# A change to a kernel

A Trainium2 kernel in Tile for eight cores. Each change is traced through the code before it is run; then its result is given, and at the end why.

## The inputs

From the reference program:

~~~python
kernel_name = 'mk_adaln_d1_jaxref_r2_3463e7'
~~~

The reference program's inputs, by name, type and shape, before any split over the cores:

~~~text
L0_attn_x: bfloat16 [4, 2048, 512]
L0_attn_Wq: bfloat16 [512, 512]
L0_attn_bq: bfloat16 [512]
L0_attn_Wk: bfloat16 [512, 512]
L0_attn_bk: bfloat16 [512]
L0_attn_Wv: bfloat16 [512, 512]
L0_attn_bv: bfloat16 [512]
L0_attn_Wo: bfloat16 [512, 512]
L0_attn_bo: bfloat16 [512]
L0_ffn_Wg: bfloat16 [512, 16]
L0_ffn_bg: bfloat16 [16]
L0_ffn_W1: bfloat16 [16, 512, 2048]
L0_ffn_b1: bfloat16 [16, 2048]
L0_ffn_W2: bfloat16 [16, 2048, 512]
L0_ffn_b2: bfloat16 [16, 512]
L0_c: bfloat16 [4, 512]
L0_wmod: bfloat16 [512, 3072]
~~~

## The kernel

This version passes the check below.

~~~python
import concourse.bass as bass
from concourse import mybir
from concourse.bass import IndirectOffsetOnAxis
BF = mybir.dt.bfloat16
F32 = mybir.dt.float32
I32 = mybir.dt.int32
U32 = mybir.dt.uint32
ALU = mybir.AluOpType
ACTF = mybir.ActivationFunctionType
AX = mybir.AxisListType
GROUPS = [list(range(8))]
ROW = 259
SCALE = 1.0 / 32 ** 0.5
EPS = 1e-5
ALL = ("core_a", "core_b", "hbm")
def input_shard_spec():
    return {
        "L0_wmod": (None, ALL),
        "L0_attn_Wk": (None, ALL),
        "L0_attn_Wo": (ALL, None),
        "L0_ffn_W1": (ALL, None, None),
        "L0_ffn_b1": (ALL, None),
        "L0_ffn_W2": (ALL, None, None),
        "L0_ffn_b2": (ALL, None),
    }
def kernel(tc, ins, outs):
    nc = tc.nc
    V, S, G, T, SY = nc.vector, nc.scalar, nc.gpsimd, nc.tensor, nc.sync
    x4 = ins["L0_attn_x"]
    xflat = x4.rearrange("b l d -> (b l) d")
    out = outs[0].rearrange("b l d -> (b l) d")
    pid = nc.partition_id()
    xg = nc.dram_tensor("xg", [8192, ROW], I32)
    def after(later, earlier, why):
        tc.add_manual_dep(
            later.ins, earlier.ins.name,
            mybir.DependencyInfo(mybir.DependencyClass.Sync, mybir.DependencyReason.DATA), reason=why)
    with (
        tc.sbuf_pool(name="const", bufs=1) as cp,
        tc.sbuf_pool(name="wts", bufs=1) as wp,
        tc.psum_pool(name="ps", bufs=1) as ps,
    ):
        att = tc.sbuf_pool(name="att", bufs=2)
        kp = att.__enter__()
        S.preload_act_table_set("natural_log_exp_and_others")
        def early(shape, dt, name):
            return kp.tile(shape, dt, name=name, bufs=1)
        def tp_ps(shape, dt=BF):
            return ps.tile(shape, dt, name="tp", tag="tp", bufs=2)
        def mm_ps(shape, dt=F32):
            return ps.tile(shape, dt, name="mm", tag="mm", bufs=3)
        def sm_ps(shape, dt=F32):
            return ps.tile(shape, dt, name="sm", tag="sm", bufs=2)
        def load(eng, shape, name, src, dt=BF, pool=None):
            t = early(shape, dt, name) if pool is None else pool.tile(shape, dt, name=name)
            eng.dma_start(out=t[:], in_=src)
            return t
        c_sb = load(SY, [4, 512], "c_sb", ins["L0_c"][:, :])
        wm = load(S, [128, 4, 384], "wm", ins["L0_wmod"].rearrange("(t p) f -> p t f", p=128))
        vr = early([40, 128], BF, "vr")
        SY.dma_start(out=vr[32:36, :], in_=ins["L0_attn_bq"].rearrange("(t p) -> t p", p=128))
        SY.dma_start(out=vr[36:40, :], in_=ins["L0_attn_bv"].rearrange("(t p) -> t p", p=128))
        SY.dma_start(out=vr[0:32, :], in_=ins["L0_ffn_b1"].rearrange("e (t p) -> (e t) p", p=128))
        Wko = load(S, [128, 4, 64], "Wko", ins["L0_attn_Wk"].rearrange("(t p) d -> p t d", p=128))
        Wq = load(S, [128, 4, 512], "Wq", ins["L0_attn_Wq"].rearrange("(t p) d -> p t d", p=128))
        Woo = load(SY, [64, 512], "Woo", ins["L0_attn_Wo"][:, :])
        xt = early([128, 8, 512], BF, "xt")
        xv = xflat.rearrange("(j k p) d -> p j k d", k=8, p=128)
        def load_x(lo, hi, dep=None):
            d = SY.dma_start(out=xt[:, lo:hi, :], in_=xv[:, lo:hi, bass.ds(pid, 1), :])
            if dep is not None:
                after(d, dep, "the second half comes behind the modulation")
        load_x(0, 2)
        S_sb = load(SY, [64, 512], "S_sb", x4.rearrange("b (n s) d -> (b n) s d", s=128)[:, 0, :])
        Wv = load(SY, [128, 4, 512], "Wv", ins["L0_attn_Wv"].rearrange("(t p) d -> p t d", p=128))
        load_x(2, 4)
        bo4 = early([4, 512], BF, "bo4")
        Wg = cp.tile([128, 4, 16], BF, name="Wg")
        bg4 = early([4, 16], BF, "bg4")
        b2r = cp.tile([1, 2, 512], BF, name="b2r")
        def late_loads(dep):
            load_x(4, 8, dep)
            SY.dma_start(out=bo4[:], in_=ins["L0_attn_bo"].rearrange("(o d) -> o d", o=1).to_broadcast([4, 512]))
            SY.dma_start(out=Wg[:], in_=ins["L0_ffn_Wg"].rearrange("(t p) e -> p t e", p=128))
            SY.dma_start(out=bg4[:], in_=ins["L0_ffn_bg"].rearrange("(o d) -> o d", o=1).to_broadcast([4, 16]))
            SY.dma_start(out=b2r[:], in_=ins["L0_ffn_b2"].rearrange("(o e) d -> o e d", o=1))
        W1s = [wp.tile([128, 4, 2048], BF, name="W1_%d" % e, bufs=1) for e in range(2)]
        W2s = [wp.tile([128, 16, 512], BF, name="W2_%d" % e, bufs=1) for e in range(2)]
        def load_w1(e, dep):
            for t in range(4):
                d = SY.dma_start(out=W1s[e][:, t, :], in_=ins["L0_ffn_W1"][e, t * 128:(t + 1) * 128, :])
                after(d, dep, "weights come behind the attention's loads")
        def load_w2(e, dep):
            for t in range(4):
                d = SY.dma_start(
                    out=W2s[e][:, t * 4:(t + 1) * 4, :],
                    in_=ins["L0_ffn_W2"][e, t * 512:(t + 1) * 512, :].rearrange("(t p) d -> p t d", p=128))
                after(d, dep, "weights come behind the attention's loads")
        def band(t, pat, lo, width, cm):
            G.affine_select(out=t, in_=t, pattern=pat, compare_op=ALU.is_ge, fill=0.0, base=lo, channel_multiplier=cm)
            G.affine_select(out=t, in_=t, pattern=[[-st, n] for st, n in pat], compare_op=ALU.is_ge, fill=0.0,
                            base=width - 1 - lo, channel_multiplier=-cm)
        ident = cp.tile([128, 128], BF, name="ident")
        identf = cp.tile([128, 128], F32, name="identf")
        with tc.high_priority():
            for one in (ident, identf):
                G.memset(one[:], 1.0)
                G.affine_select(out=one[:], in_=one[:], pattern=[[-1, 128]], compare_op=ALU.is_equal,
                                fill=0.0, base=0, channel_multiplier=1)
        warm = early([128, 512], BF, "warm")
        V.memset(warm[:], 0.0)
        wps = ps.tile([128, 512], F32, name="warmps", tag="ix", bufs=1)
        for i in range(6):
            T.matmul(wps[:], lhsT=warm[:, 0:128], rhs=warm[:], start=True, stop=True)
        triu = cp.tile([128, 128], BF, name="triu")
        G.memset(triu[:], 1.0)
        G.affine_select(out=triu[:], in_=triu[:], pattern=[[1, 128]], compare_op=ALU.is_gt,
                        fill=0.0, base=0, channel_multiplier=-1)
        ones = cp.tile([128, 128], BF, name="ones")
        G.memset(ones[:], 1.0)
        epsb = cp.tile([128, 1], F32, name="epsb")
        G.memset(epsb[:], EPS)
        zer = cp.tile([128, 64], F32, name="zer")
        G.memset(zer[:], 0.0)
        iota_i = cp.tile([128, 128], I32, name="iota_i")
        G.iota(iota_i[:], pattern=[[1, 128]], base=0, channel_multiplier=0)
        selT = cp.tile([4, 4, 128], BF, name="selT")
        G.tensor_copy(selT[:], ident[0:4, 0:4].unsqueeze(2).to_broadcast([4, 4, 128]))
        bsel = cp.tile([4, 64], BF, name="bsel")
        G.memset(bsel[:], 1.0)
        band(bsel[:], [[1, 64]], 0, 16, -16)
        moff = cp.tile([4, 64], BF, name="moff")
        G.tensor_scalar(moff[:], bsel[:], -1.0, 1e30, op0=ALU.add, op1=ALU.mult)
        pid2 = cp.tile([128, 2], I32, name="pid2")
        V.tensor_copy(pid2[:], iota_i[:, bass.ds(pid * 2, 2)])
        own = cp.tile([64, 8, 1], BF, name="own")
        V.tensor_copy(own[:], ident[0:64, 0:64].rearrange("p (j k) -> p j k", k=8)[:, :, bass.ds(pid, 1)])
        selh = cp.tile([64, 8, 128], BF, name="selh")
        prow_i = cp.tile([128, 1], I32, name="prow_i")
        G.iota(prow_i[:], pattern=[[0, 1]], base=1, channel_multiplier=1)
        prow = cp.tile([128, 1], F32, name="prow")
        G.tensor_copy(prow[:], prow_i[:])
        blkf = cp.tile([128, 64], BF, name="blkf")
        G.tensor_copy(blkf[:], iota_i[:, 0:64])
        shift = cp.tile([32, 4, 128], BF, name="shift")
        G.memset(shift[:], 1.0)
        G.affine_select(out=shift[:], in_=shift[:], pattern=[[-32, 4], [1, 128]], compare_op=ALU.is_equal,
                        fill=0.0, base=0, channel_multiplier=-1)
        ET = mybir.EngineType
        order = tc.manual_schedule(engines={ET.PE, ET.DVE, ET.Activation, ET.Pool})
        order.__enter__()
        def rstd_of(dst, var, n, P=128):
            lnv = kp.tile([P, n], F32, name="lnv%d" % n, bufs=4)
            S.activation(lnv[:], var, ACTF.Ln, bias=epsb[0:P, :])
            S.activation(dst, lnv[:], ACTF.Exp, scale=-0.5)
        Mb = early([128, 8, 5, 64], BF, "Mb")
        Nb = early([128, 8, 5, 64], BF, "Nb")
        Mloc = early([128, 5, 64], BF, "Mloc")
        Nloc = early([128, 5, 64], BF, "Nloc")
        G.memset(Mloc[:, 4, :], 0.0)
        G.memset(Nloc[:, 4, :], 0.0)
        mod = early([4, 8, 384], F32, "mod")
        mymod = early([4, 384], F32, "mymod")
        cc0 = tc.collective(replica_groups=GROUPS, shared_outs=[mod[:], Mb[:], Nb[:]], sems=3)
        cc = cc0.__enter__()
        modf = mod[:].rearrange("p a b -> p (a b)")
        def mrow(i):
            return modf[:, i * 512:(i + 1) * 512]
        cps0 = sm_ps([128, 4, 4], BF)
        for t in range(4):
            T.transpose(cps0[:, t, :], c_sb[:, t * 128:(t + 1) * 128], ident[0:4, 0:4])
        es = early([128, 4, 4], F32, "es")
        S.activation(es[:], cps0[:], ACTF.Exp, scale=-1.0)
        V.tensor_scalar(es[:], es[:], 1.0, None, op0=ALU.add)
        V.reciprocal(es[:], es[:])
        sT = early([128, 4, 4], F32, "sT")
        V.tensor_tensor(sT[:], es[:], cps0[:], op=ALU.mult)
        shi = early([128, 4, 4], BF, "shi")
        V.tensor_copy(shi[:], sT[:])
        slo = early([128, 4, 4], BF, "slo")
        V.tensor_tensor(slo[:], sT[:], shi[:], op=ALU.subtract)
        vps = tp_ps([128, 40])
        T.transpose(vps[:], vr[:], ident[0:40, 0:40])
        vcol = cp.tile([128, 40], F32, name="vcol")
        S.copy(vcol[:], vps[:])
        b4 = cp.tile([128, 8, 4], BF, name="b4")
        V.tensor_copy(b4[:], vcol[:, 32:40].unsqueeze(2).to_broadcast([128, 8, 4]))
        mps = mm_ps([4, 384])
        for i, st in enumerate((shi, slo)):
            for t in range(4):
                T.matmul(mps[:], lhsT=st[:, t, :], rhs=wm[:, t, :], start=(i == 0 and t == 0), stop=(i == 1 and t == 3))
        S.copy(mymod[:], mps[:])
        inc_mod = cc.remote_dma_broadcast_einops(mod[:], mymod[:], remote_sem=cc.sems[0], repeat="R p f -> S p R f")
        def product(dst, full, own, bias, loc, sem):
            p = mm_ps([128, 5, 64])
            for it in range(4):
                for et in range(4):
                    T.matmul(p[:, it, :], lhsT=full[:, et, it * 128:(it + 1) * 128], rhs=own[:, et, :], start=et == 0, stop=et == 3)
            for et in range(4):
                T.matmul(p[0:4, 4, :], lhsT=b4[:, bias + et, :], rhs=own[:, et, :], start=et == 0, stop=et == 3)
            S.copy(loc[:, 0:4, :], p[:, 0:4, :])
            last = S.copy(loc[0:4, 4, :], p[0:4, 4, :])
            return cc.remote_dma_broadcast_einops(
                dst[:].rearrange("p r a b -> p r (a b)"), loc[:].rearrange("p a b -> p (a b)"),
                remote_sem=sem, repeat="R p f -> S p R f"), last
        inc_m, _ = product(Mb, Wq, Wko, 0, Mloc, cc.sems[1])
        wop = tp_ps([128, 4, 64])
        for et in range(4):
            T.transpose(wop[:, et, :], Woo[:, et * 128:(et + 1) * 128], ident[0:64, 0:64])
        WoTo = early([128, 4, 64], BF, "WoTo")
        mvs = early([128, 8, 2], F32, "mvs")
        rs1 = early([128, 8], F32, "rs1")
        xhs = {}
        hT = early([128, 4, 8, 128], BF, "hT")
        def ln1_stats(j):
            st = kp.tile([128, 6], F32, name="st", bufs=4)
            V.bn_stats(st[:], xt[:, j, :])
            V.bn_aggr(mvs[:, j, :], st[:])
        def ln1_xh(j, eng):
            xhs[j] = kp.tile([128, 512], BF, name="xh", bufs=6)
            eng.tensor_scalar(xhs[j][:], xt[:, j, :], mvs[:, j, 0:1], rs1[:, j:j + 1], op0=ALU.subtract, op1=ALU.mult)
        def ln1_t(j):
            p = tp_ps([128, 4, 128])
            for t in range(4):
                T.transpose(p[:, t, :], xhs[j][:, t * 128:(t + 1) * 128], ident[:])
            return p
        def ln1_h(j, eng, p=None):
            b = j // 2
            p = ln1_t(j) if p is None else p
            for t in range(4):
                sc, bi = ca1[:, t, b:b + 1], cols[:, 0, t, b:b + 1]
                if eng is S or (eng is None and t < 2):
                    S.activation(hT[:, t, j, :], p[:, t, :], ACTF.Identity, bias=bi, scale=sc)
                else:
                    V.tensor_scalar(hT[:, t, j, :], p[:, t, :], sc, bi, op0=ALU.mult, op1=ALU.add)
        cols = cp.tile([128, 4, 4, 4], F32, name="cols")
        ca1 = cp.tile([128, 4, 4], F32, name="ca1")
        cb1 = cp.tile([128, 4, 4], F32, name="cb1")
        sbT = cp.tile([128, 4, 4], BF, name="sbT")
        gab = early([4, 512], BF, "gab")
        def mod_cols():
            ps_ = sm_ps([128, 4, 4, 4])
            for k, i in enumerate((0, 1, 3, 4)):
                for t in range(4):
                    T.transpose(ps_[:, k, t, :], modf[:, i * 512 + t * 128:i * 512 + (t + 1) * 128], identf[0:4, 0:4])
            V.tensor_copy(cols[:], ps_[:])
        def pair_rstd(j):
            rstd_of(rs1[:, j:j + 2], mvs[:, j:j + 2, 1], 2)
        ln1_stats(0)
        ln1_stats(1)
        V.tensor_copy(WoTo[:], wop[:])
        stS = kp.tile([64, 6], F32, name="stS")
        V.bn_stats(stS[:], S_sb[:])
        mvS = kp.tile([64, 2], F32, name="mvS")
        V.bn_aggr(mvS[:], stS[:])
        pair_rstd(0)
        rsS = kp.tile([64, 1], F32, name="rsS")
        rstd_of(rsS[:], mvS[:, 1:2], 1, 64)
        ln1_xh(0, V)
        ln1_xh(1, V)
        V.tensor_scalar(S_sb[:], S_sb[:], mvS[:, 0:1], rsS[:], op0=ALU.subtract, op1=ALU.mult)
        inc_n, _ = product(Nb, Wv, WoTo, 4, Nloc, cc.sems[2])
        t0, t1 = ln1_t(0), ln1_t(1)
        ln1_stats(2)
        G.tensor_copy(selh[:], own[:].to_broadcast([64, 8, 128]))
        cc.wait_inc(cc.sems[0], inc_mod, acquire=[mod[:]])
        mod_cols()
        V.tensor_scalar(ca1[:], cols[:, 1, :, :], 1.0, None, op0=ALU.add)
        pS = sm_ps([128, 4, 64], BF)
        for t in range(4):
            T.transpose(pS[:, t, :], S_sb[:, t * 128:(t + 1) * 128], ident[0:64, 0:64])
        ln1_h(0, V, t0)
        ln1_h(1, S, t1)
        hST = early([128, 4, 64], BF, "hST")
        hSf = early([128, 4, 4, 16], F32, "hSf")
        V.tensor_tensor(hSf[:], pS[:].rearrange("p t (b n) -> p t b n", b=4),
                        ca1[:].unsqueeze(3).to_broadcast([128, 4, 4, 16]), op=ALU.mult)
        V.tensor_tensor(hST[:].rearrange("p t (b n) -> p t b n", b=4), hSf[:],
                        cols[:, 0, :, :].unsqueeze(3).to_broadcast([128, 4, 4, 16]), op=ALU.add)
        tab = cp.tile([4, 3, 512], BF, name="tab")
        G.tensor_scalar(tab[:, 0, :], mrow(4), 1.0, None, op0=ALU.add)
        G.tensor_copy(tab[:, 1, :], mrow(3))
        up, dn, ge = (kp.tile([4, 512], F32, name=n, bufs=1) for n in ("gup", "gdn", "gge"))
        G.tensor_scalar(up[:], mrow(5), 0.25, None, op0=ALU.max)
        G.tensor_scalar(dn[:], mrow(5), -0.25, None, op0=ALU.min)
        G.tensor_scalar(ge[:], mrow(5), 0.0, None, op0=ALU.is_ge)
        G.tensor_tensor(up[:], up[:], dn[:], op=ALU.subtract)
        G.tensor_tensor(up[:], up[:], ge[:], op=ALU.mult)
        G.tensor_tensor(tab[:, 2, :], up[:], dn[:], op=ALU.add)
        for i in range(7):
            T.matmul(wps[:], lhsT=warm[:, 0:128], rhs=warm[:], start=True, stop=True)
        cc.wait_inc(cc.sems[1], inc_m, acquire=[Mb[:]])
        M = early([128, 4, 512], BF, "M")
        M4 = M[:].rearrange("p a (r b) -> p a r b", r=8)
        Mv = Mb[:].rearrange("p r a b -> p a r b")
        kbr = early([1, 512], BF, "kbr")
        V.tensor_copy(kbr[:].rearrange("p (r b) -> p r b", r=8), Mb[0:1, :, 4, :])
        S.copy(M4[:, :, 6:8, :], Mv[:, 0:4, 6:8, :])
        got_m = V.tensor_copy(M4[:, :, 0:6, :], Mv[:, 0:4, 0:6, :])
        late_loads(got_m)
        load_w1(0, got_m)
        sg = kp.tile([4, 512], F32, name="sg", bufs=1)
        mg = kp.tile([4, 512], F32, name="mg", bufs=1)
        S.activation(mg[:], mrow(2), ACTF.Abs, scale=2.0)
        kps = sm_ps([128, 4, 2], BF)
        for jt in range(4):
            T.transpose(kps[:, jt, 0:1], kbr[:, jt * 128:(jt + 1) * 128], ident[0:1, 0:1])
        kb = cp.tile([128, 4], F32, name="kb")
        V.tensor_scalar(kb[:], kps[:, :, 0], SCALE, None, op0=ALU.mult)
        qTs = {}
        def q_half(p, b, half, k):
            if half == 0 and k == 0:
                qTs[b] = kp.tile([128, 4, 256], BF, name="qT", bufs=3)
            jt = 2 * half + k
            for it in range(4):
                T.matmul(p[:, k, :], lhsT=M[:, it, jt * 128:(jt + 1) * 128],
                         rhs=hT[:, it, 2 * b:2 * b + 2, :].rearrange("p a s -> p (a s)"), start=it == 0, stop=it == 3)
        def q_out(p, b, half):
            for k in range(2):
                jt = 2 * half + k
                S.activation(qTs[b][:, jt, :], p[:, k, :], ACTF.Identity, bias=kb[:, jt:jt + 1], scale=SCALE)
        def make_q(b, half):
            p = mm_ps([128, 2, 256])
            q_half(p, b, half, 0)
            q_half(p, b, half, 1)
            q_out(p, b, half)
        def softmax_a(sc, P, n, tag):
            nb = kp.tile([P, 1], F32, name="nb" + tag)
            V.tensor_reduce(nb[:], sc, axis=AX.X, op=ALU.max, negate=True)
            sm = kp.tile([P, 1], F32, name="smm" + tag)
            ex = kp.tile([P, n], F32, name="ex" + tag)
            S.activation(ex[:], sc, ACTF.Exp, bias=nb[:], accum_out=sm[:])
            return ex, sm
        def softmax_b(dst, ex, sm):
            V.reciprocal(sm[:], sm[:])
            V.tensor_scalar(dst, ex[:], sm[:], None, op0=ALU.mult)
        qsp = sm_ps([128, 4, 64])
        for jt in range(4):
            for it in range(4):
                T.matmul(qsp[:, jt, :], lhsT=M[:, it, jt * 128:(jt + 1) * 128], rhs=hST[:, it, :], start=it == 0, stop=it == 3)
        ln1_stats(3)
        pair_rstd(2)
        qS = early([128, 4, 64], BF, "qS")
        V.scalar_tensor_tensor(qS[:], qsp[:], SCALE, kb[:].unsqueeze(2).to_broadcast([128, 4, 64]), op0=ALU.mult, op1=ALU.add)
        make_q(0, 0)
        gps = sm_ps([64, 64])
        for it in range(4):
            T.matmul(gps[:], lhsT=qS[:, it, :], rhs=hST[:, it, :], start=it == 0, stop=False)
        T.matmul(gps[:], lhsT=bsel[:], rhs=moff[:], start=False, stop=True)
        ln1_xh(2, V)
        ln1_xh(3, V)
        V.tensor_scalar(sg[:], mrow(2), 0.0, -0.5, op0=ALU.is_ge, op1=ALU.add)
        V.scalar_tensor_tensor(gab[:], mg[:], 0.5, sg[:], op0=ALU.max, op1=ALU.mult)
        ag = early([64, 64], BF, "ag")
        exg, smg = softmax_a(gps[:], 64, 64, "g")
        make_q(0, 1)
        softmax_b(ag[:], exg, smg)
        t2 = ln1_t(2)
        gbcs = []
        def gate_rows(b):
            p = mm_ps([128, 512])
            T.matmul(p[:], lhsT=selT[:, b, :], rhs=gab[:], start=True, stop=True)
            gbc = early([128, 512], BF, "gbc%d" % b)
            if b == 0:
                V.tensor_copy(gbc[:], p[:])
            else:
                S.copy(gbc[:], p[:])
            gbcs.append(gbc)
        t3 = ln1_t(3)
        g8 = mm_ps([64, 512])
        T.matmul(g8[:], lhsT=bsel[:], rhs=gab[:], start=True, stop=True)
        ga8 = early([64, 512], BF, "ga8")
        cc.wait_inc(cc.sems[2], inc_n, acquire=[Nb[:]])
        cc0.__exit__(None, None, None)
        live = [dict() for _ in range(8)]
        def scores(a):
            d = live[a]
            ba, s = divmod(a, 2)
            sc = sm_ps([128, 128])
            for it in range(4):
                T.matmul(sc[:], lhsT=qTs[ba][:, it, s * 128:(s + 1) * 128], rhs=hT[:, it, a, :], start=it == 0, stop=it == 3)
            d["ex"], d["sm"] = softmax_a(sc[:], 128, 128, "a")
        gate_rows(0)
        scores(0)
        rrow = early([4, 512], BF, "rrow")
        V.scalar_tensor_tensor(rrow[:].rearrange("p (r a) -> p r a", r=8), Nb[0:4, :, 4, :], 2.0,
                               bo4[:].rearrange("p (r a) -> p r a", r=8), op0=ALU.mult, op1=ALU.add)
        vsp = mm_ps([64, 512])
        for it in range(4):
            T.matmul(vsp[:], lhsT=hST[:, it, :], rhs=Nb[:, :, it, :], start=it == 0, stop=it == 3)
        S.copy(ga8[:], g8[:])
        agp = sm_ps([64, 64], BF)
        T.transpose(agp[:], ag[:], ident[0:64, 0:64])
        agT = early([64, 64], BF, "agT")
        V.tensor_copy(agT[:], agp[:])
        vS = early([64, 512], BF, "vS")
        S.copy(vS[:], vsp[:])
        ln1_h(2, V, t2)
        ln1_h(3, S, t3)
        R = early([64, 512], BF, "R")
        def head_rows():
            rp8 = mm_ps([64, 512])
            T.matmul(rp8[:], lhsT=bsel[:], rhs=rrow[:], start=True, stop=False)
            T.matmul(rp8[:], lhsT=agT[:], rhs=vS[:], start=False, stop=True)
            V.tensor_tensor(R[:], rp8[:], ga8[:], op=ALU.mult)
        lhi = cp.tile([4, 16], BF, name="lhi")
        llo = cp.tile([4, 16], BF, name="llo")
        WgB = cp.tile([128, 4, 4, 16], BF, name="WgB")
        def second_rows():
            V.tensor_scalar(cb1[:], cols[:, 3, :, :], 1.0, None, op0=ALU.add)
            V.tensor_copy(sbT[:], cols[:, 2, :, :])
            lps = sm_ps([4, 16])
            for it in range(4):
                T.matmul(lps[:], lhsT=sbT[:, it, :], rhs=Wg[:, it, :], start=it == 0, stop=it == 3)
            for b in range(4):
                V.tensor_tensor(WgB[:, b, :, :], Wg[:], cb1[:, :, b:b + 1].to_broadcast([128, 4, 16]), op=ALU.mult)
            lrow = cp.tile([4, 16], F32, name="lrow")
            V.tensor_tensor(lrow[:], lps[:], bg4[:], op=ALU.add)
            V.tensor_copy(lhi[:], lrow[:])
            V.tensor_tensor(llo[:], lrow[:], lhi[:], op=ALU.subtract)
        xr = cp.tile([128, 8, ROW], I32, name="xr")
        Ejs = [cp.tile([128, 8], U32, name="E%d" % j) for j in range(8)]
        mk = cp.tile([128, 2, 64], BF, name="mk")
        cum = cp.tile([128, 2, 65], BF, name="cum")
        G.memset(cum[:], 0.0)
        slots = cp.tile([32, 64], F32, name="slots")
        G.memset(slots[:], 0.0)
        metas = [xr[:, j, 256:259].bitcast(F32) for j in range(8)]
        x1s = [xr[:, j, 0:256].bitcast(BF) for j in range(8)]
        def tick(t):
            a = t if t < 8 else None
            b = t - 1 if 0 <= t - 1 < 8 else None
            c = t - 2 if 0 <= t - 2 < 8 else None
            e = t + 4 if t < 4 else None
            if a is not None:
                d = live[a]
                ba = a // 2
                if a > 0:
                    scores(a)
            if c is not None:
                xh2T = kp.tile([128, 4, 128], BF, name="xh2T")
                p = tp_ps([128, 4, 128])
                for q in range(4):
                    T.transpose(p[:, q, :], live[c]["xh2"][:, q * 128:(q + 1) * 128], ident[:])
                S.copy(xh2T[:], p[:])
            if t in ROUTES:
                route_mask(*ROUTES[t])
            if b is not None:
                st = kp.tile([128, 6], F32, name="st", bufs=4)
                V.bn_stats(st[:], x1s[b])
                V.bn_aggr(metas[b][:, 0:2], st[:])
            if a is not None:
                vp = mm_ps([128, 512])
                for it in range(4):
                    T.matmul(vp[:], lhsT=hT[:, it, a, :], rhs=Nb[:, :, it, :], start=it == 0, stop=it == 3)
                at = kp.tile([128, 128], BF, name="at")
                softmax_b(at[:], d["ex"], d["sm"])
            if b is not None:
                rstd_of(metas[b][:, 1:2], metas[b][:, 1:2], 1)
            if t == 0:
                head_rows()
            if a is not None:
                v = kp.tile([128, 512], BF, name="v")
                V.tensor_tensor(v[:], vp[:], gbcs[ba][:], op=ALU.mult)
            if e is not None:
                ln1_stats(e)
                rstd_of(rs1[:, e:e + 1], mvs[:, e, 1:2], 1)
            if t < 6:
                qp = mm_ps([128, 2, 256])
                q_half(qp, t // 2 + 1, t % 2, 0)
            if c is not None:
                lp = sm_ps([128, 16])
                for q in range(4):
                    T.matmul(lp[:], lhsT=xh2T[:, q, :], rhs=WgB[:, c // 2, q, :], start=q == 0, stop=False)
                T.matmul(lp[:], lhsT=selT[:, c // 2, :], rhs=lhi[:], start=False, stop=False)
                T.matmul(lp[:], lhsT=selT[:, c // 2, :], rhs=llo[:], start=False, stop=True)
            if a is not None:
                p = tp_ps([128, 128])
                T.transpose(p[:], at[:], ident[:])
                atT = kp.tile([128, 128], BF, name="atT")
                S.copy(atT[:], p[:])
            if b is not None:
                live[b]["xh2"] = kp.tile([128, 512], BF, name="xh2", bufs=3)
                V.tensor_scalar(live[b]["xh2"][:], x1s[b], metas[b][:, 0:1], metas[b][:, 1:2], op0=ALU.subtract, op1=ALU.mult)
            if e is not None:
                ln1_xh(e, V)
            if c is not None:
                m8 = kp.tile([128, 8], F32, name="m8")
                i8 = kp.tile([128, 8], U32, name="i8", bufs=3)
                V.max_with_indices(m8[:], i8[:], lp[:])
                nm = kp.tile([128, 1], F32, name="nm")
                V.tensor_scalar(nm[:], m8[:, 0:1], -1.0, None, op0=ALU.mult)
                ex2 = kp.tile([128, 16], F32, name="ex2")
                sm2 = kp.tile([128, 1], F32, name="sm2")
                S.activation(ex2[:], lp[:], ACTF.Exp, bias=nm[:], accum_out=sm2[:])
                live[c]["inc"] = cc.remote_dma_broadcast_einops(
                    Ejs[c][:], i8[:, 0:1], remote_sem=cc.sems[c], repeat="R p f -> S p (R f)")
            if t < 6:
                q_half(qp, t // 2 + 1, t % 2, 1)
                q_out(qp, t // 2 + 1, t % 2)
            if c is not None:
                V.reciprocal(metas[c][:, 2:3], sm2[:])
                live[c]["incx"] = cc.remote_dma_broadcast_einops(
                    xg[c * 1024:(c + 1) * 1024, :], xr[:, c, :], remote_sem=cc.sems[8 + c], repeat="R p f -> S (R p) f")
            if t in ROUTES:
                route_keys(*ROUTES[t])
            if a is not None:
                op = mm_ps([128, 512])
                T.matmul(op[:], lhsT=ident[:], rhs=xt[:, a, :], start=True, stop=False)
                T.matmul(op[:], lhsT=selh[:, a, :], rhs=R[:], start=False, stop=False)
                T.matmul(op[:], lhsT=atT[:], rhs=v[:], start=False, stop=True)
            if e is not None:
                te = ln1_t(e)
            if a is not None:
                S.copy(x1s[a], op[:])
            if e is not None:
                ln1_h(e, None, te)
            if t == 0:
                second_rows()
            if t in (1, 3, 5):
                gate_rows((t + 1) // 2)
            if t - 1 in ROUTES:
                route_slots(*ROUTES[t - 1])
            if t >= 5:
                arrive(t - 5)
        ROUTES = {5: (0, 2), 7: (2, 2), 9: (4, 2), 10: (6, 1), 11: (7, 1)}
        def route_mask(j, n):
            w, bl = 8 * n, slice(8 * j, 8 * (j + n))
            for k in range(n):
                cc.wait_inc(cc.sems[j + k], live[j + k]["inc"], acquire=[Ejs[j + k][:]])
                live[j]["seen"] = V.tensor_tensor(
                    mk[:, :, 8 * (j + k):8 * (j + k + 1)], Ejs[j + k][:].unsqueeze(1).to_broadcast([128, 2, 8]),
                    pid2[:].unsqueeze(2).to_broadcast([128, 2, 8]), op=ALU.is_equal)
            for e in range(2):
                V.tensor_tensor_scan(cum[:, e, 8 * j + 1:8 * j + w + 1], mk[:, e, bl], zer[:, 0:w],
                                     cum[:, e, 8 * j:8 * j + 1], op0=ALU.add, op1=ALU.add)
            rp = ps.tile([128, 2, w], F32, name="rp%d" % n, tag="ix", bufs=1)
            T.matmul(rp[:], lhsT=triu[:], rhs=mk[:, :, bl], start=True, stop=False)
            T.matmul(rp[:], lhsT=ones[:], rhs=cum[:, :, bl], start=False, stop=True)
            live[j]["pos"] = rp
        def route_keys(j, n):
            w, bl = 8 * n, slice(8 * j, 8 * (j + n))
            pos = live[j]["pos"]
            def rt(shape, dt, name):
                return kp.tile(shape, dt, name="%s%d" % (name, n), bufs=1 if n == 2 else 2)
            ok = rt([128, 2, w], F32, "ok")
            V.scalar_tensor_tensor(ok[:], pos[:], 512.0, mk[:, :, bl], op0=ALU.is_lt, op1=ALU.mult)
            k0 = rt([128, w], F32, "k0")
            V.scalar_tensor_tensor(k0[:], pos[:, 0, :], 1.0, ok[:, 0, :], op0=ALU.add, op1=ALU.mult)
            k1 = rt([128, w], F32, "k1")
            V.scalar_tensor_tensor(k1[:], pos[:, 1, :], 513.0, ok[:, 1, :], op0=ALU.add, op1=ALU.mult)
            ki = rt([128, w], I32, "ki")
            V.scalar_tensor_tensor(ki[:], k0[:], -1.0, k1[:], op0=ALU.add, op1=ALU.add)
            hi = rt([128, w], I32, "hi")
            V.tensor_scalar(hi[:], ki[:], 5, None, op0=ALU.arith_shift_right)
            lo = rt([128, w], I32, "lo")
            V.tensor_scalar(lo[:], ki[:], 31, None, op0=ALU.bitwise_and)
            iob = iota_i[:, 0:32].unsqueeze(1).to_broadcast([128, w, 32])
            oh = rt([128, w, 32], BF, "oh")
            V.tensor_tensor(oh[:], hi[:].unsqueeze(2).to_broadcast([128, w, 32]), iob, op=ALU.is_equal)
            Bm = rt([128, w, 2, 32], BF, "Bm")
            S.activation(Bm[:, :, 0, :], oh[:], ACTF.Copy, scale=prow[:])
            A = rt([128, w, 32], BF, "A")
            V.tensor_tensor(A[:], lo[:].unsqueeze(2).to_broadcast([128, w, 32]), iob, op=ALU.is_equal)
            eng = V if n == 1 else G
            eng.tensor_tensor(Bm[:, :, 1, :], oh[:], blkf[:, bl].unsqueeze(2).to_broadcast([128, w, 32]), op=ALU.mult)
            live[j]["A"], live[j]["B"] = A, Bm
        def route_slots(j, n):
            A, Bm = live[j]["A"], live[j]["B"]
            ips = ps.tile([32, 64], F32, name="ips", tag="ix", bufs=1)
            for i in range(8 * n):
                T.matmul(ips[:], lhsT=A[:, i, :], rhs=Bm[:, i, :, :].rearrange("p a h -> p (a h)"), start=i == 0, stop=i == 8 * n - 1)
            V.tensor_tensor(slots[:], slots[:], ips[:], op=ALU.add)
        def arrive(j):
            xgj = xg[j * 1024:(j + 1) * 1024, :]
            cc.wait_inc(cc.sems[8 + j], live[j]["incx"], acquire=[xgj])
        def base(c, behind):
            rows = slice(c * 256, (c + 1) * 256)
            d = SY.dma_start(out=out[rows, :], in_=xg[rows, 0:256].bitcast(BF), cond=(pid == 0))
            if behind is not None:
                after(d, behind, "base rows come behind the exchange")
        with tc.collective(replica_groups=GROUPS, shared_outs=[xg[:, :]] + [e[:] for e in Ejs], sems=16) as cc:
            for t in range(13):
                tick(t)
            load_w2(0, live[7]["seen"])
            order.__exit__(None, None, None)
        slb = cp.tile([32, 2, 8, 4], BF, name="slb")
        V.tensor_copy(slb[:], slots[:].rearrange("p (v q h) -> p v q h", v=2, h=4))
        ip2 = sm_ps([128, 2, 8])
        for h in range(4):
            T.matmul(ip2[:], lhsT=shift[:, h, :], rhs=slb[:, :, :, h], start=h == 0, stop=h == 3)
        ipv = cp.tile([128, 2, 8], F32, name="ipv")
        V.tensor_copy(ipv[:], ip2[:])
        idp = cp.tile([128, 8], F32, name="idp")
        V.scalar_tensor_tensor(idp[:], ipv[:, 1, :], 128.0, ipv[:, 0, :], op0=ALU.mult, op1=ALU.add)
        bad = cp.tile([128, 8], F32, name="bad")
        V.tensor_scalar(bad[:], idp[:], 0.5, 16384.0, op0=ALU.is_lt, op1=ALU.mult)
        idx = cp.tile([128, 8], I32, name="idx")
        V.scalar_tensor_tensor(idx[:], idp[:], -1.0, bad[:], op0=ALU.add, op1=ALU.add)
        att.__exit__(None, None, None)
        late = tc.sbuf_pool(name="late", bufs=2, reuse_waits="tile")
        kp = late.__enter__()
        gts = []
        for q in range(8):
            gt = kp.tile([128, ROW], I32, name="gt%d" % q, bufs=1)
            G.memset(gt[:], 0)
            gts.append(gt)
        for q in range(8):
            gath = G.indirect_dma_start(out=gts[q][:], out_offset=None, in_=xg[:, :],
                                        in_offset=IndirectOffsetOnAxis(ap=idx[:, q:q + 1], axis=0),
                                        bounds_check=8191, oob_is_err=False)
        for c in range(32):
            base(c, gath)
        load_w1(1, gath)
        load_w2(1, gath)
        bti = cp.tile([128, 8], I32, name="bti")
        V.tensor_scalar(bti[:], idx[:], 11, None, op0=ALU.arith_shift_right)
        ohb = cp.tile([128, 8, 4], BF, name="ohb")
        V.tensor_tensor(ohb[:], bti[:].unsqueeze(2).to_broadcast([128, 8, 4]),
                        iota_i[:, 0:4].unsqueeze(1).to_broadcast([128, 8, 4]), op=ALU.is_equal)
        obp = tp_ps([4, 8, 128])
        for q in range(8):
            T.transpose(obp[:, q, :], ohb[:, q, :], ident[:])
        obT = cp.tile([4, 8, 128], BF, name="obT")
        V.tensor_copy(obT[:], obp[:])
        idall = kp.tile([128, 8, 8], I32, name="idall", bufs=1)
        yas = [kp.tile([128, 8, 512], BF, name="ya%d" % q, bufs=1) for q in range(8)]
        def prep(q):
            meta = gts[q][:, 256:259].bitcast(F32)
            xq = kp.tile([128, 512], BF, name="xq")
            V.tensor_scalar(xq[:], gts[q][:, 0:256].bitcast(BF), meta[:, 0:1], meta[:, 1:2], op0=ALU.subtract, op1=ALU.mult)
            pc = sm_ps([128, 512])
            T.matmul(pc[:], lhsT=obT[:, q, :], rhs=tab[:, 0, :], start=True, stop=True)
            h1 = kp.tile([128, 512], F32, name="h1")
            V.tensor_tensor(h1[:], xq[:], pc[:], op=ALU.mult)
            pb = sm_ps([128, 512])
            T.matmul(pb[:], lhsT=obT[:, q, :], rhs=tab[:, 1, :], start=True, stop=True)
            h2 = kp.tile([128, 512], BF, name="h2")
            V.tensor_tensor(h2[:], h1[:], pb[:], op=ALU.add)
            p = tp_ps([128, 4, 128])
            for t in range(4):
                T.transpose(p[:, t, :], h2[:, t * 128:(t + 1) * 128], ident[:])
            hT = kp.tile([128, 4, 128], BF, name="hT", bufs=3)
            S.copy(hT[:], p[:])
            pg = sm_ps([128, 512])
            T.matmul(pg[:], lhsT=obT[:, q, :], rhs=tab[:, 2, :], start=True, stop=True)
            gbt = kp.tile([128, 512], BF, name="gbt", bufs=3)
            S.copy(gbt[:], pg[:])
            return hT, gbt
        with tc.collective(replica_groups=GROUPS, shared_outs=[idall[:]] + [y[:] for y in yas], sems=8) as cc:
            nxt = prep(0)
            for q in range(8):
                e, i = divmod(q, 4)
                hT, gbt = nxt
                if q < 7:
                    nxt = prep(q + 1)
                aT = kp.tile([128, 16, 128], BF, name="aT")
                for hg in range(4):
                    p = mm_ps([128, 4, 128])
                    for h in range(4):
                        ht = hg * 4 + h
                        for t in range(4):
                            T.matmul(p[:, h, :], lhsT=W1s[e][:, t, ht * 128:(ht + 1) * 128], rhs=hT[:, t, :], start=t == 0, stop=t == 3)
                    for h in range(4):
                        ht = hg * 4 + h
                        bcol = vcol[:, e * 16 + ht:e * 16 + ht + 1]
                        if h % 2:
                            S.activation(aT[:, ht, :], p[:, h, :], ACTF.Relu, bias=bcol)
                        else:
                            V.tensor_scalar(aT[:, ht, :], p[:, h, :], bcol, 0.0, op0=ALU.add, op1=ALU.max)
                p = mm_ps([128, 512])
                for ht in range(16):
                    T.matmul(p[:], lhsT=aT[:, ht, :], rhs=W2s[e][:, ht, :], start=ht == 0, stop=False)
                T.matmul(p[:], lhsT=ones[0:1, :], rhs=b2r[:, e, :], start=False, stop=True)
                meta = gts[q][:, 256:259].bitcast(F32)
                y1 = kp.tile([128, 512], F32, name="y1")
                V.scalar_tensor_tensor(y1[:], p[:], meta[:, 2:3], gbt[:], op0=ALU.mult, op1=ALU.mult)
                y2 = kp.tile([128, 512], BF, name="y2")
                V.tensor_tensor(y2[:], y1[:], gts[q][:, 0:256].bitcast(BF), op=ALU.add)
                inc = 0
                if q == 0:
                    inc += cc.remote_dma_broadcast_einops(idall[:], idx[:], remote_sem=cc.sems[0], repeat="R p f -> S p R f")
                inc += cc.remote_dma_broadcast_einops(yas[q][:], y2[:], remote_sem=cc.sems[q], repeat="R p f -> S p R f")
                cc.wait_inc(cc.sems[q], inc, acquire=[yas[q][:]] + ([idall[:]] if q == 0 else []))
                for r in range(8):
                    sc_i = G.indirect_dma_start(out=out[:, :], out_offset=IndirectOffsetOnAxis(ap=idall[:, r, q:q + 1], axis=0),
                                                in_=yas[q][:, r, :], in_offset=None, bounds_check=8191, oob_is_err=False)
                    tc.declare_no_dep(sc_i.ins, group="sc", reason="rows of distinct tokens")
                    tc.add_to_no_dep_group("sc", sc_i.ins)
        late.__exit__(None, None, None)
~~~

## The check

Each version is built for the chip and then run in the instruction-level simulator with its race detector on. The run must end, and the outputs must be finite and agree with the reference within bounds. A version can fail by a data race, a semaphore race, a deadlock, NaN or inf, wrong values, a read of memory that it has not written, or a refusal by the build. The simulator fills memory that was never written with NaN and refuses most reads of bytes that still belong to an earlier tile. Tile gives a tile its slot at its first write; tiles of one tag take their slots in the order in which the code first writes them, while other ready work may be reordered; a deadlock over slots is found when the kernel is built.

## Change 1, to the kernel above

~~~diff
--- before.py
+++ after.py
@@ -224,15 +224,16 @@
             for t in range(4):
                 T.transpose(p[:, t, :], xhs[j][:, t * 128:(t + 1) * 128], ident[:])
             return p
-        def ln1_h(j, eng, p=None):
+        def ln1_part(j, eng, p, ts):
             b = j // 2
-            p = ln1_t(j) if p is None else p
-            for t in range(4):
+            for t in ts:
                 sc, bi = ca1[:, t, b:b + 1], cols[:, 0, t, b:b + 1]
-                if eng is S or (eng is None and t < 2):
+                if eng is S:
                     S.activation(hT[:, t, j, :], p[:, t, :], ACTF.Identity, bias=bi, scale=sc)
                 else:
                     V.tensor_scalar(hT[:, t, j, :], p[:, t, :], sc, bi, op0=ALU.mult, op1=ALU.add)
+        def ln1_h(j, eng, p=None):
+            ln1_part(j, eng, p, range(4))
         cols = cp.tile([128, 4, 4, 4], F32, name="cols")
         ca1 = cp.tile([128, 4, 4], F32, name="ca1")
         cb1 = cp.tile([128, 4, 4], F32, name="cb1")
@@ -299,6 +300,13 @@
         got_m = V.tensor_copy(M4[:, :, 0:6, :], Mv[:, 0:4, 0:6, :])
         late_loads(got_m)
         load_w1(0, got_m)
+        load_w2(0, got_m)
+        load_w1(1, got_m)
+        WgB = cp.tile([128, 4, 4, 16], BF, name="WgB")
+        G.tensor_scalar(cb1[:], cols[:, 3, :, :], 1.0, None, op0=ALU.add)
+        G.tensor_copy(sbT[:], cols[:, 2, :, :])
+        for b in range(4):
+            G.tensor_tensor(WgB[:, b, :, :], Wg[:], cb1[:, :, b:b + 1].to_broadcast([128, 4, 16]), op=ALU.mult)
         sg = kp.tile([4, 512], F32, name="sg", bufs=1)
         mg = kp.tile([4, 512], F32, name="mg", bufs=1)
         S.activation(mg[:], mrow(2), ACTF.Abs, scale=2.0)
@@ -373,6 +381,9 @@
         cc.wait_inc(cc.sems[2], inc_n, acquire=[Nb[:]])
         cc0.__exit__(None, None, None)
         live = [dict() for _ in range(8)]
+        def late_stats(e):
+            ln1_stats(e)
+            rstd_of(rs1[:, e:e + 1], mvs[:, e, 1:2], 1)
         def scores(a):
             d = live[a]
             ba, s = divmod(a, 2)
@@ -397,6 +408,7 @@
         S.copy(vS[:], vsp[:])
         ln1_h(2, V, t2)
         ln1_h(3, S, t3)
+        late_stats(4)
         R = early([64, 512], BF, "R")
         def head_rows():
             rp8 = mm_ps([64, 512])
@@ -405,15 +417,10 @@
             V.tensor_tensor(R[:], rp8[:], ga8[:], op=ALU.mult)
         lhi = cp.tile([4, 16], BF, name="lhi")
         llo = cp.tile([4, 16], BF, name="llo")
-        WgB = cp.tile([128, 4, 4, 16], BF, name="WgB")
-        def second_rows():
-            V.tensor_scalar(cb1[:], cols[:, 3, :, :], 1.0, None, op0=ALU.add)
-            V.tensor_copy(sbT[:], cols[:, 2, :, :])
+        def gate_bias():
             lps = sm_ps([4, 16])
             for it in range(4):
                 T.matmul(lps[:], lhsT=sbT[:, it, :], rhs=Wg[:, it, :], start=it == 0, stop=it == 3)
-            for b in range(4):
-                V.tensor_tensor(WgB[:, b, :, :], Wg[:], cb1[:, :, b:b + 1].to_broadcast([128, 4, 16]), op=ALU.mult)
             lrow = cp.tile([4, 16], F32, name="lrow")
             V.tensor_tensor(lrow[:], lps[:], bg4[:], op=ALU.add)
             V.tensor_copy(lhi[:], lrow[:])
@@ -437,34 +444,37 @@
                 ba = a // 2
                 if a > 0:
                     scores(a)
+            if t == 1:
+                gate_bias()
+            if t - 2 in ROUTES:
+                route_slots(*ROUTES[t - 2])
+            if t in ROUTES:
+                route_mask(*ROUTES[t])
             if c is not None:
                 xh2T = kp.tile([128, 4, 128], BF, name="xh2T")
                 p = tp_ps([128, 4, 128])
                 for q in range(4):
                     T.transpose(p[:, q, :], live[c]["xh2"][:, q * 128:(q + 1) * 128], ident[:])
                 S.copy(xh2T[:], p[:])
-            if t in ROUTES:
-                route_mask(*ROUTES[t])
             if b is not None:
                 st = kp.tile([128, 6], F32, name="st", bufs=4)
                 V.bn_stats(st[:], x1s[b])
                 V.bn_aggr(metas[b][:, 0:2], st[:])
+                rstd_of(metas[b][:, 1:2], metas[b][:, 1:2], 1)
             if a is not None:
+                at = kp.tile([128, 128], BF, name="at")
+                softmax_b(at[:], d["ex"], d["sm"])
                 vp = mm_ps([128, 512])
                 for it in range(4):
                     T.matmul(vp[:], lhsT=hT[:, it, a, :], rhs=Nb[:, :, it, :], start=it == 0, stop=it == 3)
-                at = kp.tile([128, 128], BF, name="at")
-                softmax_b(at[:], d["ex"], d["sm"])
-            if b is not None:
-                rstd_of(metas[b][:, 1:2], metas[b][:, 1:2], 1)
             if t == 0:
                 head_rows()
-            if a is not None:
-                v = kp.tile([128, 512], BF, name="v")
-                V.tensor_tensor(v[:], vp[:], gbcs[ba][:], op=ALU.mult)
             if e is not None:
-                ln1_stats(e)
-                rstd_of(rs1[:, e:e + 1], mvs[:, e, 1:2], 1)
+                ln1_xh(e, V)
+                te = ln1_t(e)
+                ln1_part(e, S, te, (0, 1))
+            if t - 1 in ROUTES:
+                route_hots(*ROUTES[t - 1])
             if t < 6:
                 qp = mm_ps([128, 2, 256])
                 q_half(qp, t // 2 + 1, t % 2, 0)
@@ -479,11 +489,10 @@
                 T.transpose(p[:], at[:], ident[:])
                 atT = kp.tile([128, 128], BF, name="atT")
                 S.copy(atT[:], p[:])
-            if b is not None:
-                live[b]["xh2"] = kp.tile([128, 512], BF, name="xh2", bufs=3)
-                V.tensor_scalar(live[b]["xh2"][:], x1s[b], metas[b][:, 0:1], metas[b][:, 1:2], op0=ALU.subtract, op1=ALU.mult)
+                v = kp.tile([128, 512], BF, name="v")
+                V.tensor_tensor(v[:], vp[:], gbcs[ba][:], op=ALU.mult)
             if e is not None:
-                ln1_xh(e, V)
+                ln1_part(e, V, te, (2, 3))
             if c is not None:
                 m8 = kp.tile([128, 8], F32, name="m8")
                 i8 = kp.tile([128, 8], U32, name="i8", bufs=3)
@@ -495,13 +504,18 @@
                 S.activation(ex2[:], lp[:], ACTF.Exp, bias=nm[:], accum_out=sm2[:])
                 live[c]["inc"] = cc.remote_dma_broadcast_einops(
                     Ejs[c][:], i8[:, 0:1], remote_sem=cc.sems[c], repeat="R p f -> S p (R f)")
+            if c == 7:
+                send_rows(6)
+            if b is not None:
+                live[b]["xh2"] = kp.tile([128, 512], BF, name="xh2", bufs=3)
+                V.tensor_scalar(live[b]["xh2"][:], x1s[b], metas[b][:, 0:1], metas[b][:, 1:2], op0=ALU.subtract, op1=ALU.mult)
             if t < 6:
                 q_half(qp, t // 2 + 1, t % 2, 1)
                 q_out(qp, t // 2 + 1, t % 2)
             if c is not None:
                 V.reciprocal(metas[c][:, 2:3], sm2[:])
-                live[c]["incx"] = cc.remote_dma_broadcast_einops(
-                    xg[c * 1024:(c + 1) * 1024, :], xr[:, c, :], remote_sem=cc.sems[8 + c], repeat="R p f -> S (R p) f")
+                if c != 6:
+                    send_rows(c)
             if t in ROUTES:
                 route_keys(*ROUTES[t])
             if a is not None:
@@ -509,21 +523,26 @@
                 T.matmul(op[:], lhsT=ident[:], rhs=xt[:, a, :], start=True, stop=False)
                 T.matmul(op[:], lhsT=selh[:, a, :], rhs=R[:], start=False, stop=False)
                 T.matmul(op[:], lhsT=atT[:], rhs=v[:], start=False, stop=True)
-            if e is not None:
-                te = ln1_t(e)
-            if a is not None:
                 S.copy(x1s[a], op[:])
-            if e is not None:
-                ln1_h(e, None, te)
-            if t == 0:
-                second_rows()
+            if e is not None and e < 7:
+                late_stats(e + 1)
             if t in (1, 3, 5):
                 gate_rows((t + 1) // 2)
             if t - 1 in ROUTES:
-                route_slots(*ROUTES[t - 1])
+                route_late(*ROUTES[t - 1])
+            if t in LAST:
+                g = LAST[t]
+                for step in (route_mask, route_keys, route_hots, route_late, route_slots):
+                    step(*g)
             if t >= 5:
                 arrive(t - 5)
-        ROUTES = {5: (0, 2), 7: (2, 2), 9: (4, 2), 10: (6, 1), 11: (7, 1)}
+                if t < 10:
+                    base(4 * (t - 5), None)
+        LAST = {9: (6, 1), 10: (7, 1)}
+        def send_rows(c):
+            live[c]["incx"] = cc.remote_dma_broadcast_einops(
+                xg[c * 1024:(c + 1) * 1024, :], xr[:, c, :], remote_sem=cc.sems[8 + c], repeat="R p f -> S (R p) f")
+        ROUTES = {5: (0, 2), 7: (2, 2), 8: (4, 2)}
         def route_mask(j, n):
             w, bl = 8 * n, slice(8 * j, 8 * (j + n))
             for k in range(n):
@@ -555,16 +574,23 @@
             V.tensor_scalar(hi[:], ki[:], 5, None, op0=ALU.arith_shift_right)
             lo = rt([128, w], I32, "lo")
             V.tensor_scalar(lo[:], ki[:], 31, None, op0=ALU.bitwise_and)
+            live[j]["hl"] = hi, lo
+        def route_hots(j, n):
+            w, bl = 8 * n, slice(8 * j, 8 * (j + n))
+            hi, lo = live[j]["hl"]
+            def rt(shape, dt, name):
+                return kp.tile(shape, dt, name="%s%d" % (name, n), bufs=1 if n == 2 else 2)
             iob = iota_i[:, 0:32].unsqueeze(1).to_broadcast([128, w, 32])
             oh = rt([128, w, 32], BF, "oh")
             V.tensor_tensor(oh[:], hi[:].unsqueeze(2).to_broadcast([128, w, 32]), iob, op=ALU.is_equal)
             Bm = rt([128, w, 2, 32], BF, "Bm")
-            S.activation(Bm[:, :, 0, :], oh[:], ACTF.Copy, scale=prow[:])
             A = rt([128, w, 32], BF, "A")
             V.tensor_tensor(A[:], lo[:].unsqueeze(2).to_broadcast([128, w, 32]), iob, op=ALU.is_equal)
             eng = V if n == 1 else G
             eng.tensor_tensor(Bm[:, :, 1, :], oh[:], blkf[:, bl].unsqueeze(2).to_broadcast([128, w, 32]), op=ALU.mult)
-            live[j]["A"], live[j]["B"] = A, Bm
+            live[j]["A"], live[j]["B"], live[j]["oh"] = A, Bm, oh
+        def route_late(j, n):
+            S.activation(live[j]["B"][:, :, 0, :], live[j]["oh"][:], ACTF.Copy, scale=prow[:])
         def route_slots(j, n):
             A, Bm = live[j]["A"], live[j]["B"]
             ips = ps.tile([32, 64], F32, name="ips", tag="ix", bufs=1)
@@ -582,7 +608,6 @@
         with tc.collective(replica_groups=GROUPS, shared_outs=[xg[:, :]] + [e[:] for e in Ejs], sems=16) as cc:
             for t in range(13):
                 tick(t)
-            load_w2(0, live[7]["seen"])
             order.__exit__(None, None, None)
         slb = cp.tile([32, 2, 8, 4], BF, name="slb")
         V.tensor_copy(slb[:], slots[:].rearrange("p (v q h) -> p v q h", v=2, h=4))
@@ -603,15 +628,15 @@
         gts = []
         for q in range(8):
             gt = kp.tile([128, ROW], I32, name="gt%d" % q, bufs=1)
-            G.memset(gt[:], 0)
+            after(G.memset(gt[:], 0), live[7]["seen"], "gathers' tiles come behind the routing's sends")
             gts.append(gt)
         for q in range(8):
             gath = G.indirect_dma_start(out=gts[q][:], out_offset=None, in_=xg[:, :],
                                         in_offset=IndirectOffsetOnAxis(ap=idx[:, q:q + 1], axis=0),
                                         bounds_check=8191, oob_is_err=False)
         for c in range(32):
-            base(c, gath)
-        load_w1(1, gath)
+            if c % 4 or c > 16:
+                base(c, gath)
         load_w2(1, gath)
         bti = cp.tile([128, 8], I32, name="bti")
         V.tensor_scalar(bti[:], idx[:], 11, None, op0=ALU.arith_shift_right)
~~~

### Trace

1. The hunks in order.
- `ln1_h` is split: `ln1_part(j, eng, p, ts)` touches `hT`, and `p=None` no longer makes a transpose.
- `load_w2(0)` and `load_w1(1)` follow `got_m`. `cb1`, `sbT`, `WgB` move to Pool.
- `late_stats` is added, and `late_stats(4)` precedes the ticks.
- `second_rows` becomes `gate_bias`, at t=1, tag `sm`.
- In `tick`, `route_slots` runs two ticks late and `route_mask` earlier. `at` moves before `vp`, `v` goes later, and `te` (tag `tp`) is read in two halves.
- `send_rows(6)` is held until c==7.
- `base(4*(t-5), None)` runs for t=5..9, and `LAST = {9: (6,1), 10: (7,1)}` runs whole routes.
- `route_keys` is split into keys, hots and late (`oh`, `A`, `Bm`).
- After the ticks, memsets depend on `live[7]["seen"]`, five bases are skipped and one `load_w1` is gone.

2. Names. `ln1_h` is called only with `t0, t1, t2, t3`, so the lost `None` branch is unused. `send_rows`, `LAST`, `route_hots`, `route_late` and `base` are all bound in the kernel body before `for t in range(13)`. `WgB` is bound once, before the ticks. `cb1` and `sbT` are bound beside `cols`.

3. Pool work. Is `Wg` written first? `late_loads(got_m)` issues its DMA before the Pool code, so the read has a producer. `cols` is SBUF, written by `V.tensor_copy(cols[:], ps_[:])`, so no PSUM operand reaches Pool; the Trainium skill states that GpSimd cannot touch PSUM. The bf16 times fp32 product has the shapes DVE used before. The skill states no rule on mixed input types for this engine; the ordinary elementwise path there computes in fp32. Pool stalls until `Wg` lands, and that DMA waits only on `got_m` (DVE), which waits on nothing later on Pool.

4. Layer-norm order. Tick 0 has e=4, and its statistics come from `late_stats(4)`. Ticks 0, 1, 2 then produce 5, 6, 7 through `e < 7`; tick 3 (e=7) produces none. `xt[:, 4:8]` is loaded by `late_loads`. Readers of `hT`: `q_half` at t=2 wants tiles 4 and 5, finished in ticks 0 and 1; at t=4 it wants 6 and 7, finished in ticks 2 and 3. All four t-values are written, (0,1) by ScalarE and (2,3) by VectorE.

5. Can tag `tp` (2 slots) deadlock, now that `te` lives past the `at` transpose? From te4, if the two slots were to alternate: te4 A, at0 B, te5 A, at1 B, xh2p0 A, te6 B, at2 A, xh2p1 B. te5 would need the DVE half of te4, which sits in tick 0. at2 would need `S.copy(xh2T...)`, earlier in tick 2 on ScalarE. xh2p1 would need te6's DVE half, in tick 2. Every release precedes its need in program order on its engine.

6. Tag `mm` (3 slots), with `v` after `qp`. First writes run vp0, rp8, qp0, op0, vp1, qp1, op1, gp1, vp2. g8 is already read by `S.copy(ga8[:], g8[:])`. Even if op0 had to take vp0's slot: `v` is emitted before `op`, and on DVE only `R`, `ln1_xh(4)` and earlier work precede it. PE has already passed rp8 by then; te4 waits on `ln1_xh(4)`, which waits on statistics from before the tick. op1 takes op0's slot, emptied by `S.copy(x1s[a], op[:])`. No cycle forms.

7. Tag `sm`: sc0, sc1, lps at t=1, then sc2, lp. lps takes sc0's slot, whose two readers belong to `scores(0)`. `lhi`/`llo` are first read at t=2 (c=0), after t=1.

8. Tag `ix` (1 slot) and single-buffer routing tiles:
- t=5 mask(0), keys(0); t=6 hots(0), late(0); t=7 slots(0), mask(2), keys(2).
- t=8 mask(4), hots(2), keys(4), late(2).
- t=9 slots(2), hots(4), late(4), then mask through slots of (6,1).
- t=10 slots(4), then (7,1).

Is `rp` read out before the next `ix` tile? keys(2) closes its bank at t=7, keys(4) at t=8 before slots(2). `hi2`/`lo2` of (2,2) are read by hots(2) before keys(4) overwrites them in tick 8. `A2`/`Bm2` of (2,2) are read by slots(2) before hots(4) writes at t=9, and (0,2)'s are read at t=7 before t=8. `oh2` has its last reader, late(2), in tick 8. The (6,1) group uses other tags (`A1`), so (4,2)'s tiles survive to t=10. Adding (6,1) to `slots` before (4,2) changes only the order of a sum of disjoint one-hots.

9. Prefix `cum`: mask(6,1) starts from column 48, written by mask(4,2)'s scan to 8*4+16=48; mask(7,1) from 56. Masks still run 0, 2, 4, 6, 7.

10. Exchange waits. mask(4,2) at t=8 needs `inc` of 5, sent at t=7; (6,1) at t=9 needs 6, sent at t=8; (7,1) at t=10 needs 7, sent at t=9. `send_rows(6)` at t=9 comes after `metas[6][:, 2:3]`, written at t=8, and before arrive(6) at t=11. Row 7 goes out at t=9, arrive(7) at t=12. Each semaphore keeps one sender call and one wait; no core waits for something a peer issues later in the program than the same wait.

11. Early `base`. t=5..9 give c=0,4,8,12,16, rows starting 0, 1024, 2048, 3072, 4096, all inside the group just acquired by `arrive(t-5)` (`acquire=[xgj]`). Might a remote write still land there? Each group is sent once, into its own 1024 rows. Reading a shared output inside its collective after the acquire is also how `Ejs` and `yas` are used. The final loop takes `c % 4 or c > 16`, so 20, 24, 28 remain and each of 32 blocks is written once, before the scatters of `out[:, :]`.

12. `Bm` halves: Pool or DVE writes index 1, ScalarE index 0 through `route_late`, both before `route_slots` in every group. `live[7]["seen"]` exists from mask(7,1). The W tiles in `wp` have one buffer each and no previous tenant; `load_w2(1)` stays. No tile shape grows.

13. Weighing. No line found reads unwritten bytes, and no slot cycle forms. The riskiest new access is the in-collective read of `xg` by `base`, closed by `arrive(t-5)` just above it. Second is the longer-lived `te` in two `tp` slots, closed in step 5. The forecast is a pass, with residual doubt on the conditional DMA inside the ordered region.

Verdict before the run: it passes the check (chance of passing: 79 in 100).

### Result

The version passed the check.

## Why change 1 passed

A near version deadlocked:

~~~text
concourse.bass_interp.DeadlockException: Deadlock detected!
Tile A2_1317 (needed by I-1318, InstTensorTensor from kernel.py::584) is waiting for a slot of tag 'A2' (without tag= or offset=, a tile's tag is its name) of pool 'att' (bufs=1); all of that tag's slots are held by A2_1262.
Tile Bm2_1316 (needed by I-1319, InstTensorTensor from kernel.py::586) is waiting for a slot of tag 'Bm2' (without tag= or offset=, a tile's tag is its name) of pool 'att' (bufs=1); all of that tag's slots are held by Bm2_1261.
Tile ips_1353 (needed by I-1354, InstMatmult from kernel.py::594) is waiting for a slot of tag 'ix' of pool 'ps' (bufs=1); all of that tag's slots are held by rp1_1304.
[cut]
~~~

From that version to this one (the hunks that bear on the fault; 3 others are left out):

~~~diff
--- before.py
+++ after.py
@@ -447,4 +447,6 @@
             if t == 1:
                 gate_bias()
+            if t - 2 in ROUTES:
+                route_slots(*ROUTES[t - 2])
             if t in ROUTES:
                 route_mask(*ROUTES[t])
@@ -529,15 +531,17 @@
             if t - 1 in ROUTES:
                 route_late(*ROUTES[t - 1])
-            if t - SLOTLAG in ROUTES:
-                route_slots(*ROUTES[t - SLOTLAG])
+            if t in LAST:
+                g = LAST[t]
+                for step in (route_mask, route_keys, route_hots, route_late, route_slots):
+                    step(*g)
             if t >= 5:
                 arrive(t - 5)
                 if t < 10:
                     base(4 * (t - 5), None)
-        SLOTLAG = 2
+        LAST = {9: (6, 1), 10: (7, 1)}
         def send_rows(c):
             live[c]["incx"] = cc.remote_dma_broadcast_einops(
                 xg[c * 1024:(c + 1) * 1024, :], xr[:, c, :], remote_sem=cc.sems[8 + c], repeat="R p f -> S (R p) f")
-        ROUTES = {5: (0, 2), 7: (2, 2), 8: (4, 2), 9: (6, 1), 10: (7, 1)}
+        ROUTES = {5: (0, 2), 7: (2, 2), 8: (4, 2)}
         def route_mask(j, n):
             w, bl = 8 * n, slice(8 * j, 8 * (j + n))
~~~

The tightest place is tick 9, with one `ix` bank and one slot each for `A2` and `Bm2` (`bufs=1 if n == 2 else 2`). In the passing version `if t - 2 in ROUTES: route_slots(...)` stands ahead of `route_mask` and `route_hots`. So slots(2,2) reads the old `A2`/`Bm2` and takes `ix` before hots(4,2) writes new ones. `rp2` of (4,2) was already read by keys(4,2) in tick 8. Route (6,1) then runs whole at the end of the tick through `LAST`.

In the near version `ROUTES` held `9: (6, 1)` and `route_slots` stood at the tick's end, with `SLOTLAG = 2`. In tick 9 mask(6,1) took `ix` as `rp1_1304`. hots(4,2) on VectorE needed `A2_1317`, and its Pool product needed `Bm2_1316`, whose slots were still held by `A2_1262` and `Bm2_1261`, those of (2,2), the group that wrote these tags just before (4,2). Their reader slots(2,2) needed `ips_1353`, which waited for `rp1_1304`. keys(6,1), which reads `rp1_1304`, comes after hots(4,2) on VectorE, and `tc.manual_schedule` covers that engine: a cycle.

The deciding rule comes from the message and the code: a slot frees only when its readers have run. Here slots(2,2), which would free `A2` and `Bm2`, waits for `ix`, and the reader that would free `ix`, keys(6,1), stands behind the waiting hots(4,2) in VectorE's order. The build stopped, so nothing reached a chip.

The trace in hindsight. The forecast was right. Step 8 decided it: it put slots(2) at t=9 before hots(4) and before the mask of (6,1), the two orders the near version lacked. Its other order, keys(4) before slots(2), held in both versions.

Step 7 is false: "sc0, sc1, lps at t=1" and "lps takes sc0's slot". `agp = sm_ps([64, 64], BF)` comes between `scores(0)` and tick 1, so the order is sc0, agp, sc1, lps, and if the two slots alternate lps follows agp, read by `V.tensor_copy(agT[:], agp[:])`. The tag still closes.

Step 3 also misstates a wait, in "that DMA waits only on `got_m`". In `late_loads` only `load_x(4, 8, dep)` is tied to `got_m`; the DMA of `Wg` has no such edge. Its conclusion stands, since that DMA waits on nothing later on Pool.

The pass settles, for this simulator, the early `base` reads and the `tp` order of step 5. Step 3's mixed-type Pool product rested on a silent skill page; its behaviour on a chip is not run.

To carry over. When pipeline stages that share single-buffer tags are moved between ticks, check that the old tile's last reader, and the readers of any bank it needs, are emitted before the new tile's first writer on each in-order engine.
